# A change to a kernel

A Trainium2 kernel in raw Bass. Each change is traced through the code before it is run; then its result is given, and at the end why.

## The inputs

From the reference program:

~~~python
kernel_name = 'mk_early_fusion_d2_tok_img1024_r4_2afa81'
~~~

The reference program's inputs, by name, type and shape:

~~~text
x: float32 [8, 256, 256, 1]
txt: float32 [8, 32, 256]
L0_tok_Wa: float32 [1024, 1]
L0_tok_ba: float32 [1]
L0_tok_Wd1: float32 [3072, 3]
L0_tok_bd1: float32 [3]
L0_tok_Wd2: float32 [12288, 3]
L0_tok_bd2: float32 [3]
L0_tok_Wd3: float32 [49152, 3]
L0_tok_bd3: float32 [3]
L0_attn_Wq: float32 [256, 256]
L0_attn_bq: float32 [256]
L0_attn_Wk: float32 [256, 256]
L0_attn_bk: float32 [256]
L0_attn_Wv: float32 [256, 256]
L0_attn_bv: float32 [256]
L0_ffn_router_weight: float32 [8, 256]
L0_ffn_correction_bias: float32 [8]
L0_ffn_w_gate: float32 [8, 256, 128]
L0_ffn_w_up: float32 [8, 256, 128]
L0_ffn_w_down: float32 [8, 128, 256]
L0_ffn_sw_gate: float32 [256, 128]
L0_ffn_sw_up: float32 [256, 128]
L0_ffn_sw_down: float32 [128, 256]
L1_attn_Wq: float32 [256, 256]
L1_attn_bq: float32 [256]
L1_attn_Wk: float32 [64, 256]
L1_attn_bk: float32 [64]
L1_attn_Wv: float32 [64, 256]
L1_attn_bv: float32 [64]
L1_attn_Wo: float32 [256, 256]
L1_attn_bo: float32 [256]
L1_ffn_gate_w: float32 [8, 256]
L1_ffn_lb_bias: float32 [8]
L1_ffn_expert_gate_w: float32 [8, 128, 256]
L1_ffn_expert_up_w: float32 [8, 128, 256]
L1_ffn_expert_down_w: float32 [8, 256, 128]
L1_ffn_shared_gate_w: float32 [256, 256]
L1_ffn_shared_up_w: float32 [256, 256]
L1_ffn_shared_down_w: float32 [256, 256]
~~~

## The kernel

This version passes the check below. Parts that the changes do not touch are left out, as marked.

~~~python
from contextlib import ExitStack
import concourse.bass as bass
from concourse import mybir
ALU = mybir.AluOpType
ACT = mybir.ActivationFunctionType
AX_X = mybir.AxisListType.X
F32 = mybir.dt.float32
F32R = mybir.dt.float32r
ds = bass.ds
P = 128
IMGS = 8
RG = P // IMGS
SIDE = 256
D = 256
KC = D // P
ROWS = SIDE // RG
TXT_T = 2
NT = ROWS + TXT_T
TOK = NT * P
POS = TOK // IMGS
GT = 3
# ... lines 22 to 28 stand in the diff
NGQ, HPG, HD = 4, 4, 16
HQ = HPG * POS
KT = 96
NKT = POS // KT
CW = 384
NCH = NGQ * NKT * (HQ // CW)
NU = NCH // 2
NRA, NRB = 4, 5
NQB = 3
NS = NGQ * HQ // P
TILE, MROW = 64, 48
NSH = NS // 2
# ... lines 41 to 43 left out
WCOLS = {0: (9 * KC * P, 9 * KC * P, 9 * D), 1: (10 * KC * P, 10 * KC * P, 10 * D)}
# ... lines 45 to 54 left out
    def settle(self):
        self.eng.wait_ge(self.sem, self.base + self.n)
# ... lines 57 to 63 left out
def build(nc, A, out):
# ... lines 65 to 74 left out
    def keep(name, shape, dt=F32):
        size = 4
        for n in shape[1:]:
            size *= n
        t = at(name, shape, dt, top[0])
        top[0] += (size + 31) // 32 * 32
        return t
    h = keep("h", [P, NT, D])
    xTh = keep("xTh", [P, KC, TOK], F32R)
    xTl = keep("xTl", [P, KC, TOK], F32R)
    ident = keep("ident", [P, P])
    same_img = keep("same_img", [P, P])
    far_mask = keep("far_mask", [P, P])
    spread = keep("spread", [P, 2, P])
    halves = keep("halves", [P, 2])
    ones = keep("ones", [P, P])
    stats = keep("stats", [P, NT, 6])
# ... lines 92 to 99 stand in the diff
    bo1 = keep("bo1", [P, D])
    cb0 = keep("cb0", [P, NE])
    lb1 = keep("lb1", [P, NE])
    rw = [keep(f"rw{x}", [P, KC, NE]) for x in range(2)]
    rwh = [keep(f"rwh{x}", [P, KC, NE], F32R) for x in range(2)]
    rwl = [keep(f"rwl{x}", [P, KC, NE], F32R) for x in range(2)]
    cmb = keep("cmb", [P, NT, 10])
    R1 = top[0]
# ... lines 108 to 127 left out
    o[0] = max(o[0], R1 + 2 * 3 * 10 * D * 4 + 4 * sum(WCOLS[0]))
# ... lines 129 to 137 left out
    wb = [base0 + NT * D * 4]
# ... lines 139 to 141 left out
    assert wb[0] <= base0 + NT * D * 4 + 2 * KC * TOK * 4
# ... lines 143 to 161 left out
    W_raw, W_h, W_l = [], [], []
    assert wd0_at <= R1 + 2 * FW and R1 + 2 * FW + 4 * sum(WCOLS[0]) <= wd0_end
    for L in range(2):
        n = sum(WCOLS[L])
        h_, l_, r_ = ((0, 1, 2), (1, 2, 0))[L]
        W_h.append(at(f"W{L}h", [P, n], F32R, R1 + h_ * FW))
        W_l.append(at(f"W{L}l", [P, n], F32R, R1 + l_ * FW))
        W_raw.append(at(f"W{L}raw", [P, n], F32, R1 + r_ * FW))
    def w_part(t, L, part):
        ne = 9 + L
        a = sum(WCOLS[L][:part])
        v = t[:, a:a + WCOLS[L][part]]
# ... lines 174 to 176 left out
    sc = seq("sc", [P, NT, NE], cur=fk)
    sv = seq("sv", [P, NT, NE], cur=fk)
    ra = seq("ra", [P, NT, NE, NE], cur=fk)
    t1 = seq("t1", [P, NT, NE], cur=fk)
    t2 = seq("t2", [P, NT, NE], cur=fk)
    t3 = seq("t3", [P, NT, NE], cur=fk)
# ... lines 183 to 189 left out
    QS = [seq(f"QS{p}", [P, NGQ // 2 * HQ], F32R, cur=k1) for p in range(NQB)]
    KS = [seq(f"KS{p}", [P, NGQ // 2 * POS], F32R, cur=k1) for p in range(NQB)]
    PR = seq("PR", [P, (NRA + NRB) * 3, CW], cur=k1)
    VA = [seq(f"VA{p}", [P, NKT, NGQ, 32], cur=k1) for p in range(2)]
    qf = [seq(f"qf{p}", [P, 3, POS], cur=k1) for p in range(2)]
    qh = seq("qh", [P, 3, POS], F32R, cur=k1)
    ql = seq("ql", [P, 3, POS], F32R, cur=k1)
    MX = seq("MX", [P, 2, P], cur=k1)
    Mh = seq("Mh", [NSH, 2, P], F32R, cur=k1)
    Ml = seq("Ml", [NSH, 2, P], F32R, cur=k1)
    xn1 = at("xn1", [P, 2, GT, D], F32, k1[0])
    yr = [seq(f"yr{p}", [P, NGQ, POS], cur=k1) for p in range(3)]
    SW = NGQ * HPG * POS // P
    sm = seq("sm", [P, SW], cur=k1)
    rec = seq("rec", [P, SW], cur=k1)
    neg1 = at("neg1", [2, NGQ // 2 * POS], F32, k1[0])
# ... lines 206 to 208 left out
    recb = at("recb", [P, NGQ, POS], F32, ak[0])
    a1raw = seq("a1raw", [P, KC, 3 * P], cur=ak)
    lgT = seq("lgT", [NE, 2, GW], cur=ak)
    assert ak[0] - 4 * NGQ * POS >= max(k1[0], o[0], wk[0], hk[0])
# ... lines 213 to 217 left out
    PS = ctx.enter_context(nc.psum_tensor("PS", [P, 8, 512], F32))
    scrH = nc.dram_tensor("scrH", (IMGS, P, 3, POS), F32, kind="Internal").ap()
    scrL = nc.dram_tensor("scrL", (IMGS, P, 3, POS), F32, kind="Internal").ap()
    scrS = nc.dram_tensor("scrS", (IMGS, HPG, NGQ, POS), F32, kind="Internal").ap()
    scrR = nc.dram_tensor("scrR", (IMGS, HPG, NGQ, POS), F32, kind="Internal").ap()
    scrM = nc.dram_tensor("scrM", (IMGS, 2, NS, P), F32, kind="Internal").ap()
    S = {}
    def sem(name):
        if name not in S:
# ... lines 227 to 233 stand in the diff
        w_hi0 w_split0 w_hi1 w_split1
        e_const e_a1h e_a1 e_bo
        e_pr e_prev e_split e_out e_in0 e_in1 e_in2 e_in3 e_vt e_va e_s e_mx e_mT e_msplit e_mout e_min0 e_min1
        e_st e_exp e_avt e_yr e_so e_sums e_ro e_rb e_rec e_y e_yt e_sb e_yl e_hi3
        g_wo g_res""".split()
    for n in names:
        sem(n)
    for c in "cep":
        for n in ("xn", "T", "hi", "lo"):
            sem(f"{c}_{n}")
    for L in range(2):
        for n in ("lg", "lgT", "lgt", "st", "sig", "lraw", "tot", "sum", "cmb", "gu", "silu", "mul", "ah", "al", "dn", "acc"):
            sem(f"f{L}_{n}")
# ... lines 247 to 251 left out
    def img(t, i):
        return t.rearrange("p (j c) -> p j c", j=NT)[:, :, ds(i * RG, RG)]
    def stack_in(eng, i, a):
        eng.wait_ge(s["e_out"], 32 * (i + 1))
        wait(eng, s["e_st"], (i - 2) * NU)
        for n, src in enumerate((scrH, scrH, scrL)):
            r = TILE * a + n * HD
            eng.dma_start(QS[i % NQB][r:r + HD, :].bitcast(F32).rearrange("d (h q) -> d h q", h=8),
                         src[i, :, a, :].rearrange("(h d) q -> d h q", d=HD)).then_inc(s[f"e_in{a + 2 * (i % 2)}"], 16)
        for n, src in enumerate((scrH, scrL, scrH)):
            r = TILE * a + n * HD
            eng.dma_start(KS[i % NQB][r:r + HD, :].bitcast(F32).rearrange("d (g q) -> d g q", g=2),
                         src[i, a * 2 * HD:(a + 1) * 2 * HD, 2, :].rearrange("(g d) q -> d g q", d=HD)).then_inc(s[f"e_in{a + 2 * (i % 2)}"], 16)
    @block.sync
    def _(sp):
# ... lines 267 to 271 left out
        sp.dma_start(h[:, ROWS:NT, :], A["txt"]).then_inc(s["d_txt"], 16)
        sp.dma_start(spread[:, :, :], A["spread"]).then_inc(s["d_const"], 16)
        sp.dma_start(halves[:, :], A["halves"]).then_inc(s["d_const"], 16)
        sp.dma_start(lbias[:, :], A["lbias"].broadcast_to([P, 10])).then_inc(s["d_bias"], 16)
        sp.dma_start(qkv_raw[:, :, :, :], A["qkv0"]).then_inc(s["d_qkv"], 16)
        sp.dma_start(bqk0[:, :], A["bqk0"]).then_inc(s["d_small"], 16)
        sp.dma_start(bv0[:, :], A["bv0"].broadcast_to([P, D])).then_inc(s["d_small"], 16)
        sp.dma_start(bq1[:, :], A["bq1"]).then_inc(s["d_small"], 16)
        sp.dma_start(bo1[:, :], A["bo1"].broadcast_to([P, D])).then_inc(s["d_small"], 16)
        sp.dma_start(cb0[:, :], A["cb0"].broadcast_to([P, NE])).then_inc(s["d_small"], 16)
        sp.dma_start(lb1[:, :], A["lb1"].broadcast_to([P, NE])).then_inc(s["d_small"], 16)
# ... lines 283 to 287 left out
        sp.dma_start(W_raw[0][:, :], A["w0"]).then_inc(s["d_w0"], 16)
        def minus_ones(p):
            for a in range(2):
                r = TILE * a + MROW
                sp.dma_start(KS[p][r:r + 2, :].bitcast(F32), neg1[:, :]).then_inc(s["d_wo"], 16)
        def stack_out(i):
            sp.wait_ge(s["e_split"], 3 * (i + 1))
            sp.dma_start(scrH[i], qh[:, :, :].bitcast(F32)).then_inc(s["e_out"], 16)
            sp.dma_start(scrL[i], ql[:, :, :].bitcast(F32)).then_inc(s["e_out"], 16)
        def max_out(i, b):
            sp.wait_ge(s["e_msplit"], 2 * i + b + 1)
            for n, src in enumerate((Mh, Ml)):
                sp.dma_start(scrM[i, n, b * NSH:(b + 1) * NSH], src[:, b].bitcast(F32)).then_inc(s["e_mout"], 16)
        def max_in(i, b):
            sp.wait_ge(s["e_mout"], 32 * (2 * i + b + 1))
            for a in range(2):
# ... lines 304 to 331 stand in the diff
        with sp.Fori(0, NG) as g:
            sp.wait_ge(s["f1_acc"], 10 * (g + 1))
            sp.dma_start(out[:, ds(g * GT, GT), :], h[:, ds(g * GT, GT), :]).then_inc(s["d_out"], 16)
        sp.wait_ge(s["d_out"], 16 * NG)
    @block.gpsimd
# ... lines 337 to 348 stand in the diff
        pool.wait_ge(s["d_small"], 16 * 8)
        pool.wait_ge(s["qkv_hi"], 2)
        for L in range(2):
            nc.gpsimd.tensor_tensor(rwl[L][:, :, :], rw[L][:, :, :], rwh[L][:, :, :].bitcast(F32), ALU.subtract).then_inc(s["rw_split0"], 1)
        n0 = sum(WCOLS[0]) // NG
        def l0(i):
            pool.wait_ge(s["b_aqk"], 2 * i + 1)
            wait(pool, s["b_d2"], i)
# ... lines 357 to 363 left out
            nc.gpsimd.tensor_tensor(W_l[0][:, ds(i * n0, n0)], W_raw[0][:, ds(i * n0, n0)], W_h[0][:, ds(i * n0, n0)].bitcast(F32), ALU.subtract).then_inc(s["w_split0"], 1)
# ... lines 365 to 368 left out
        nc.gpsimd.tensor_tensor(a1l[:, :, :], a1raw[:, :, :], a1h[:, :, :].bitcast(F32), ALU.subtract).then_inc(s["e_a1"], 1)
        pool.wait_ge(s["f0_acc"], NG * 9)
        nc.gpsimd.memset(neg1[:, :], -1.0).then_inc(s["e_const"], 1)
        nc.gpsimd.memset(MX[:, :, :], 0.0).then_inc(s["e_const"], 1)
        def low_halves(i):
            for m in range(3):
# ... lines 375 to 377 left out
                nc.gpsimd.tensor_tensor(ql[:, m], qf[i % 2][:, m], qh[:, m].bitcast(F32), ALU.subtract).then_inc(s["e_split"], 1)
        low_halves(0)
        for p in range(2):
            own(nc.gpsimd.memset(VA[p][:, :, :, :], 0.0))
        own.settle()
        for p in range(2):
            own(nc.gpsimd.memset(VA[p][0:KT, :, 0::2, HD:HD + 1], 1.0))
            own(nc.gpsimd.memset(VA[p][0:KT, :, 1::2, 0:1], 1.0))
        own(nc.gpsimd.memset(recb[:, :, :], 0.0))
# ... lines 387 to 392 stand in the diff
            nc.gpsimd.tensor_tensor(recb[:, :, :], yr[i % 3][:, :, :], recb[:, :, :], ALU.mult).then_inc(s["e_y"], 1)
            pool.wait_ge(s["e_y"], i + 1)
            for q in range(NGQ // 2):
                nc.gpsimd.tensor_tensor(img(yT[:, q, :], i), recb[:, 2 * q, :].rearrange("p (j c) -> p j c", j=NT),
                                        recb[:, 2 * q + 1, :].rearrange("p (j c) -> p j c", j=NT), ALU.add).then_inc(s["e_yt"], 1)
        for it in range(1, IMGS + 3):
            if live(it, -1):
                low_halves(it + 1)
            if live(it, 4) and not last_image(it - 4):
                divide(it - 4)
            if 3 <= it < 6:
                for j in range((it - 3) * NG, (it - 2) * NG):
# ... lines 405 to 414 stand in the diff
    @block.scalar
    def _(act):
        A_ = nc.scalar.activation
        for j in range(NCK // 4):
            act.wait_ge(s["t_T"], j + 1)
            A_(detT[:, j * 4 * P:(j + 1) * 4 * P], PS[:, j % 6, :], ACT.Copy).then_inc(s["t_ev"], 1)
        act.wait_ge(s["d_qkv"], 16)
        A_(qkv_h[:, :, :, :], qkv_raw[:, :, :, :], ACT.Copy).then_inc(s["qkv_hi"], 1)
        act.wait_ge(s["d_small"], 16 * 8)
        A_(rwh[0][:, :, :], rw[0][:, :, :], ACT.Copy)
        A_(rwh[1][:, :, :], rw[1][:, :, :], ACT.Copy).then_inc(s["qkv_hi"], 1)
        act.wait_ge(s["wex_in"], 1)
        A_(wex[:, 0:9], wex[:, 0:9], ACT.Exp)
        A_(wex[:, 9:10], lg[:, 9:10], ACT.Exp, scale=-1.0).then_inc(s["wex_ready"], 1)
        act.wait_ge(s["wts_ready"], 1)
        for n in (2, 1, 0):
            c = 3 * (2 - n) + 2
            A_(dsc[n][:, :, :], det[n][:, 2], ACT.Copy, scale=wts[:, c:c + 1]).then_inc(s["dsc_ready"], 1)
        roots = [0]
        def std(a, n):
            roots[0] += 1
            act.wait_ge(s["var_ready"], roots[0])
            A_(rstd[:, a:a + n], mt[:, 0, a:a + n], ACT.Sqrt).then_inc(s["std_ready"], 1)
        std(0, GT)
        n0 = sum(WCOLS[0]) // NG
        def ln_hi(i):
            act.wait_ge(s["b_T"], i + 1)
            wait(act, s["b_v"], i)
            A_(xwh[:, :, :].rearrange("p k (t c) -> p t k c", t=GT), group_ps(2).rearrange("p t (k c) -> p t k c", k=KC), ACT.Copy).then_inc(s["b_hi"], 1)
        def l0(i, prev, cur, nxt):
            if cur:
                wait(act, s["b_qs"], i)
                act.wait_ge(s["b_dqk"], 2 * i + 1)
                A_(qsq[:, :, :], qT[:, :, :], ACT.Square).then_inc(s["b_aqk"], 1)
            if prev:
                act.wait_ge(s["b_pt"], i)
                wait(act, s["b_av"], i - 1)
                A_(PT[:, :, :], PS[:, 7, 0:GW].rearrange("p (t c) -> p t c", t=GT), ACT.Copy).then_inc(s["b_ptev"], 1)
            if cur:
                act.wait_ge(s["b_dqk"], 2 * i + 2)
                A_(ksq[:, :, :], km2[:, :, :], ACT.Square, scale=0.5).then_inc(s["b_aqk"], 1)
                act.wait_ge(s["b_v"], i + 1)
                wait(act, s["b_av"], i)
                A_(v_sb[:, :, :], group_ps(4), ACT.Copy).then_inc(s["b_vev"], 1)
            if nxt:
                ln_hi(i + 1)
            if cur:
                if isinstance(i, int) and i == 0:
                    act.wait_ge(s["d_w0"], 16)
                A_(W_h[0][:, ds(i * n0, n0)], W_raw[0][:, ds(i * n0, n0)], ACT.Copy).then_inc(s["w_hi0"], 1)
# ... lines 465 to 467 left out
                for t in range(GT):
                    ins = A_(Pm[:, t], dm[:, t], ACT.Exp, bias=hb[:, t:t + 1], scale=-0.5, accum_out=rs[:, t:t + 1])
                ins.then_inc(s["b_exp"], 1)
        ln_hi(0)
        std(GT, REST)
# ... lines 473 to 477 left out
        std(0, REST)
        def high(c, g, bank):
            act.wait_ge(s[f"{c}_T"], g + 1)
            A_(xTh[:, :, ds(g * GW, GW)].rearrange("p k (t c) -> p t k c", t=GT), group_ps(bank).rearrange("p t (k c) -> p t k c", k=KC), ACT.Copy).then_inc(s[f"{c}_hi"], 1)
        def logits(L, g, b, bank):
            act.wait_ge(s[f"f{L}_lg"], g + 1)
            A_(lgT[:, b], PS[0:NE, bank, 0:GW], ACT.Copy).then_inc(s[f"f{L}_lgT"], 1)
        def prep(c, off, L=None):
            for g in range(NG):
                high(c, g, g % 2 * 2 + off)
                if g == 1:
                    std(REST, GT)
                if L is not None and g:
                    logits(L, g - 1, (g - 1) % 2, 6)
            if L is not None:
                logits(L, NG - 1, 1, 6)
        def sigmoid(L, bank):
            if L == 0:
                act.wait_ge(s["f0_lgt"], NG)
                A_(sc[:, :, :], PS[:, bank, 0:NT * NE].rearrange("p (j e) -> p j e", e=NE), ACT.Sigmoid).then_inc(s["f0_sig"], 1)
            else:
                act.wait_ge(s["f1_lraw"], 1)
                A_(sc[:, :, :], sc[:, :, :], ACT.Sigmoid).then_inc(s["f1_sig"], 1)
        def experts(L, gu):
            ne = 9 + L
            def body(r):
                for k in range(gu * ne):
# ... lines 505 to 507 left out
                    A_(sg[:, b], PS[:, b, 0:GW], ACT.Silu).then_inc(s[f"f{L}_silu"], 1)
                    act.wait_ge(s[f"f{L}_mul"], n + 1)
                    wait(act, s[f"f{L}_dn"], n - 1)
                    A_(ah[:, b], aa[:, b], ACT.Copy).then_inc(s[f"f{L}_ah"], 1)
# ... lines 512 to 516 left out
        A_(a1h[:, :, :], a1raw[:, :, :], ACT.Copy).then_inc(s["e_a1h"], 1)
# ... lines 518 to 520 left out
        std(0, REST)
# ... lines 522 to 525 left out
        def high_part(i, m):
# ... lines 527 to 529 left out
            A_(qh[:, m], qf[i % 2][:, m], ACT.Copy).then_inc(s["e_hi3"], 1)
        def turn(it):
            for U in range(NU):
                for k, n in y_at(U - 1):
                    if live(it, k):
                        y_raw(it - k, n)
                if U - 1 == VT_U and live(it, 1):
                    i = it - 1
                    if i == 0:
                        act.wait_ge(s["e_const"], 3)
                    act.wait_ge(s["e_vt"], i + 1)
                    wait(act, s["e_avt"], (i - 1) * NAV)
                    for kt in range(NKT):
                        ins = A_(VA[i % 2][0:KT, kt, :, :].rearrange("p (a x) (b d) -> p a (x b) d", x=2, b=2)[:, :, 0:4:3, :],
                                 PS[0:KT, 7, kt * P + 64:kt * P + P].rearrange("p (a b d) -> p a b d", a=2, b=2), ACT.Copy)
                    ins.then_inc(s["e_va"], 1)
                if live(it, 2):
# ... lines 547 to 554 left out
                    A_(PR[0:KT, ca:cb + 1:cb - ca, :], PS[0:KT, b:b + 2, 0:CW], ACT.Exp).then_inc(s["e_exp"], 1)
                if U - 1 in PR_U and live(it, -1) and it > 0:
                    high_part(it + 1, PR_U.index(U - 1))
                if live(it, 3) and not last_image(it - 3):
                    i = it - 3
                    if U in SUM_U:
                        b = SUM_U.index(U)
# ... lines 562 to 571 left out
                if live(it, 4) and not last_image(it - 4) and U in RB_U and it < IMGS + 2:
                    inverses_in(it - 4, RB_U.index(U))
            if it == IMGS + 1:
                for n in range(len(RB_U)):
                    inverses_in(IMGS - 2, n)
        def inverses_in(i, n):
            hh, b = divmod(n, 2)
# ... lines 579 to 581 left out
            r = 32 * hh + HD * b
            act.dma_start(recb[r:r + HD, b::2, :], scrR[i, hh, b::2].unsqueeze(0).broadcast_to([HD, NGQ // 2, POS])).then_inc(s["e_rb"], 16)
        def y_raw(i, n):
            act.wait_ge(s["e_avt"], NAV * i + NKT * (n + 1))
            wait(act, s["e_y"], i - 2)
            A_(yr[i % 3][:, Y_G[n]], PS[:, 6, 0:POS], ACT.Copy).then_inc(s["e_yr"], 1)
        for m in range(3):
            high_part(0, m)
        stack_in(act, 0, 1)
        for m in range(3):
            high_part(1, m)
# ... lines 593 to 608 stand in the diff
    def _(dve):
        V = nc.vector
        own = Own(dve, s["dve_own"])
        roots = [0]
        def moments(a, n):
            z = slice(a, a + n)
            me, mo = stats[:, z, 1], stats[:, z, 4]
            own(V.tensor_tensor(mt[:, 0, z], me, mo, ALU.add))
            own(V.tensor_tensor(mt[:, 1, z], me, mo, ALU.subtract))
            own(V.tensor_tensor(mt[:, 2, z], stats[:, z, 2], stats[:, z, 5], ALU.add))
            own.settle()
            own(V.tensor_scalar(mv[:, z, 0], mt[:, 0, z], 0.5, None, ALU.mult))
            own(V.scalar_tensor_tensor(out=mt[:, 3, z], in0=mt[:, 1, z], scalar=0.25, in1=mt[:, 1, z], op0=ALU.mult, op1=ALU.mult))
            own.settle()
            own(V.scalar_tensor_tensor(out=mv[:, z, 1], in0=mt[:, 2, z], scalar=1.0 / D, in1=mt[:, 3, z], op0=ALU.mult, op1=ALU.add))
            own.settle()
            V.tensor_scalar(mt[:, 0, z], mv[:, z, 1], LN_EPS, None, ALU.add).then_inc(s["var_ready"], 1)
        def invert(a, n):
            roots[0] += 1
            dve.wait_ge(s["std_ready"], roots[0])
            own(V.reciprocal(rstd[:, a:a + n], rstd[:, a:a + n]))
            own.settle()
        src = x_in[:, :, :]
        for n in range(NLV):
            sv4 = src.rearrange("p r (c t) -> p r c t", t=2)
            for a in range(2 if n == 0 else 1):
                z = slice(a * ROWS // 2, (a + 1) * ROWS // 2) if n == 0 else slice(None)
# ... lines 636 to 638 left out
                own(V.tensor_tensor(hi[n][:, z, :], sv4[:, z, :, 0], sv4[:, z, :, 1], ALU.subtract))
# ... lines 640 to 642 left out
            V.tensor_tensor(det[n][:, 0], lv[:, :, 0, :], lv[:, :, 1, :], ALU.subtract).then_inc(s["t_det"], 1)
            V.tensor_tensor(det[n][:, 1], hv[:, :, 0, :], hv[:, :, 1, :], ALU.add).then_inc(s["t_det"], 1)
            V.tensor_tensor(det[n][:, 2], hv[:, :, 0, :], hv[:, :, 1, :], ALU.subtract).then_inc(s["t_det"], 1)
# ... lines 646 to 653 left out
        own(V.tensor_tensor(dmul[:, :, :], PS[:, 6, 0:10 * RG].rearrange("p (n r) -> p n r", r=RG),
                            wT[:, WT_C - RG:WT_C].unsqueeze(1).broadcast_to([P, 10, RG]), ALU.mult))
# ... lines 656 to 666 left out
        V.tensor_tensor(e3, l3, wmx[:, :].unsqueeze(2).broadcast_to([P, 3, 3]), ALU.subtract).then_inc(s["wex_in"], 1)
# ... lines 668 to 680 left out
        for n in (2, 1, 0):
# ... lines 682 to 686 left out
            own(V.scalar_tensor_tensor(out=lv[:, :, 1, :], in0=det[n][:, 0], scalar=wts[:, c:c + 1], in1=u, op0=ALU.mult, op1=ALU.subtract, reverse1=True))
            dve.wait_ge(s["dsc_ready"], 3 - n)
            own(V.scalar_tensor_tensor(out=hv[:, :, 0, :], in0=det[n][:, 1], scalar=wts[:, c + 1:c + 2], in1=dsc[n][:, :, :], op0=ALU.mult, op1=ALU.add))
            own(V.scalar_tensor_tensor(out=hv[:, :, 1, :], in0=det[n][:, 1], scalar=wts[:, c + 1:c + 2], in1=dsc[n][:, :, :], op0=ALU.mult, op1=ALU.subtract))
# ... lines 691 to 694 left out
            own(V.tensor_tensor(dv[:, :, :, 1], lo[n][:, :, :], hi[n][:, :, :], ALU.subtract))
# ... lines 696 to 712 left out
        def ln_lo(i):
            dve.wait_ge(s["b_hi"], i + 1)
            V.tensor_tensor(xwl[:, :, :].rearrange("p k (t c) -> p t k c", t=GT), group_ps(2).rearrange("p t (k c) -> p t k c", k=KC),
                            xwh[:, :, :].rearrange("p k (t c) -> p t k c", t=GT).bitcast(F32), ALU.subtract).then_inc(s["b_x"], 1)
# ... lines 717 to 778 left out
        def low(c, g, bank):
            dve.wait_ge(s[f"{c}_hi"], g + 1)
            V.tensor_tensor(xTl[:, :, ds(g * GW, GW)].rearrange("p k (t c) -> p t k c", t=GT), group_ps(bank).rearrange("p t (k c) -> p t k c", k=KC),
                            xTh[:, :, ds(g * GW, GW)].rearrange("p k (t c) -> p t k c", t=GT).bitcast(F32), ALU.subtract).then_inc(s[f"{c}_lo"], 1)
# ... lines 783 to 789 left out
        def bias_logits():
            dve.wait_ge(s["f1_lgt"], NG)
            V.tensor_tensor(sc[:, :, :], PS[:, 7, 0:NT * NE].rearrange("p (j e) -> p j e", e=NE),
                            lb1[:, :].unsqueeze(1).broadcast_to([P, NT, NE]), ALU.add).then_inc(s["f1_lraw"], 1)
# ... lines 794 to 852 left out
        def average():
# ... lines 854 to 860 left out
            own(V.tensor_tensor(cmb[:, :, 0:NE], t2[:, :, :], t1[:, 2:3, :].broadcast_to([P, NT, NE]), ALU.mult))
            own.settle()
        def experts(L, gu, before_last=None):
# ... lines 864 to 870 left out
            def low(n, k):
                b = k % 2
                dve.wait_ge(s[f"f{L}_ah"], n + 1)
                wait(dve, s[f"f{L}_dn"], n - 1)
                V.tensor_tensor(al[:, b], aa[:, b], ah[:, b].bitcast(F32), ALU.subtract).then_inc(s[f"f{L}_al"], 1)
# ... lines 876 to 887 left out
            def body(r, first=False):
                for k in range(per):
# ... lines 890 to 895 left out
                    low(n, k)
# ... lines 897 to 911 left out
        def ahead(c, buf):
            invert(0, REST)
# ... lines 914 to 918 left out
        moments(REST, GT)
        prep("c", xnc, 2)
        def before_last():
            dve.wait_ge(s["f0_st"], REST)
            moments(0, REST)
# ... lines 924 to 928 left out
        moments(REST, GT)
        prep("e", xn1, 0)
        def query_rows(i, m):
            dve.wait_ge(s["e_pr"], 3 * i + m + 1)
            wait(dve, s["e_split"], 3 * (i - 1))
            if m == 2:
                wait(dve, s["e_vt"], i - 1)
            V.tensor_scalar(qf[i % 2][:, m], PS[:, project_bank(i, m), 0:POS], bq1[:, m:m + 1], (0.25, 0.25, 1.0)[m], ALU.add, ALU.mult).then_inc(s["e_prev"], 1)
        def turn(it):
            for U in range(NU):
                k, c = s_at(U)
                if live(it, k):
                    i, hf = it - k, c // (NSH // 2)
                    dve.wait_ge(s["e_s"], NSH * i + c + 1)
                    if i == 0 and c == 0:
                        dve.wait_ge(s["e_const"], 2)
                    if c % (NSH // 2) == 0:
                        wait(dve, s["e_mT"], 2 * i - 1 + hf)
                    b, z = max_bank(it, c), c % (NSH // 2)
# ... lines 948 to 955 stand in the diff
                    own.settle()
                    V.tensor_tensor(Ml[:, b], PS[0:NSH, 7, 0:P], Mh[:, b].bitcast(F32), ALU.subtract).then_inc(s["e_msplit"], 1)
                if U == REC_U and live(it, 3) and not last_image(it - 3):
                    i = it - 3
                    dve.wait_ge(s["e_sums"], 16 * (i + 1))
                    wait(dve, s["e_ro"], 16 * i)
                    V.reciprocal(rec[:, :], sm[:, :]).then_inc(s["e_rec"], 1)
                for n in last_at(it, U):
                    g = Y_G[n]
                    b = (qf[0][:, 0], qf[0][:, 1], qf[0][:, 2], qf[1][:, 0])[g]
                    if n == 0:
                        dve.wait_ge(s["e_split"], 3 * IMGS)
                    dve.wait_ge(s["e_sb"], n + 1)
                    own(V.reciprocal(b, PS[:, 7, 0:POS]))
                    own.settle()
                    dve.wait_ge(s["e_yr"], NGQ * (IMGS - 1) + n + 1)
                    V.scalar_tensor_tensor(out=b, in0=yr[(IMGS - 1) % 3][:, g], scalar=halves[:, g % 2:g % 2 + 1], in1=b, op0=ALU.mult, op1=ALU.mult)\
                        .then_inc(s["e_yl"], 1)
                    if g % 2:
                        a = (qf[0][:, 0], qf[0][:, 2])[g // 2]
                        dve.wait_ge(s["e_yl"], n + 1 + g // 2)
                        V.tensor_tensor(img(yT[:, g // 2, :], IMGS - 1), a.rearrange("p (j c) -> p j c", j=NT), b.rearrange("p (j c) -> p j c", j=NT), ALU.add)\
# ... lines 978 to 984 stand in the diff
        def residual(g):
            z = slice(g * GT, g * GT + GT)
            dve.wait_ge(s["g_wo"], g + 1)
            V.tensor_tensor(h[:, z, :], group_ps(2 * (g % 3)), h[:, z, :], ALU.add).then_inc(s["g_res"], 1)
# ... lines 989 to 1017 stand in the diff
    def _(pe):
        M = nc.tensor.matmul
        def split3(out_, pairs, start=True, stop=True):
            n = len(pairs)
            for c, (wh, wl, xh, xl) in enumerate(pairs):
                M(out_, wh, xh, start=(start and c == 0), stop=False)
                M(out_, wl, xh, start=False, stop=False)
                ins = M(out_, wh, xl, start=False, stop=(stop and c == n - 1))
            return ins
        def warm_up(n):
            for _ in range(n):
                M(PS[:, 6, 0:GW].rearrange("p (t c) -> p t c", t=GT), ones[:, :], same_img[:, :].unsqueeze(1).broadcast_to([P, GT, P]), start=True, stop=True)
        def det_transposes(j):
# ... lines 1031 to 1033 left out
            n0, n1 = sizes[0] // P, sizes[1] // P
            for c in range(4 * j, 4 * j + 4):
                at_ = flat[0][:, c * P:c * P + P] if c < n0 else flat[1][:, (c - n0) * P:(c - n0) * P + P] if c < n0 + n1 \
                    else flat[2][:, (c - n0 - n1) * P:(c - n0 - n1) * P + P]
                ins = nc.tensor.transpose(PS[:, j % 6, c % 4 * P:c % 4 * P + P], at_, ident[:, :])
            ins.then_inc(s["t_T"], 1)
        def det_dots(j):
            pe.wait_ge(s["t_ev"], j + 1)
            n0, n1 = sizes[0] // P, sizes[1] // P
            for c in range(4 * j, 4 * j + 4):
                a, first, last = (96, 0, n0 - 1) if c < n0 else (48, n0, n0 + n1 - 1) if c < n0 + n1 else (0, n0 + n1, n0 + n1 + 1)
                ins = M(PS[:, 6, a:a + 48], detT[:, c * P:c * P + P], wT[:, c * 48:c * 48 + 48], start=(c == first), stop=(c == last))
            if j == NCK // 4 - 1:
                ins = M(PS[:, 6, 144:144 + RG], detT[:, (NCK - 1) * P:NCK * P], wT[:, NCK * 48:NCK * 48 + RG], start=True, stop=True)
# ... lines 1048 to 1060 left out
        M(PS[:, 7, 0:10], same_img[:, :], lg[:, :], start=True, stop=True).then_inc(s["dots_sum"], 1)
# ... lines 1062 to 1069 left out
        def l0(i, prev, cur, nxt):
# ... lines 1071 to 1088 left out
            if prev:
# ... lines 1090 to 1093 left out
                for t in range(GT):
                    ins = M(PS[:, t // 2, (t % 2) * D:(t % 2) * D + D], PT[:, t], v_sb[:, t], start=True, stop=True)
# ... lines 1096 to 1098 left out
            if cur:
                pe.wait_ge(s["b_qs"], i + 1)
                wait(pe, s["b_dm"], i)
                for t in range(GT):
                    o_ = PS[:, 6, t * P:t * P + P]
                    c = slice(t * P, t * P + P)
                    M(o_, ones[:, :], ks[:, c], start=True, stop=False)
                    M(o_, qs[:, c], ones[:, :], start=False, stop=False)
                    M(o_, qT[:, 0, c], km2[:, 0, c], start=False, stop=False)
                    ins = M(o_, qT[:, 1, c], km2[:, 1, c], start=False, stop=True)
                ins.then_inc(s["b_d2"], 1)
        pe.wait_ge(s["qkv_split"], 1)
        pe.wait_ge(s["const_pool"], 3)
# ... lines 1112 to 1160 left out
        def experts(L, gu):
            ne = 9 + L
            per = gu * ne
            Gh, Gl = w_part(W_h[L], L, 0), w_part(W_l[L], L, 0)
            Uh, Ul = w_part(W_h[L], L, 1), w_part(W_l[L], L, 1)
            Dh, Dl = w_part(W_h[L], L, 2), w_part(W_l[L], L, 2)
            def gate_up(n, g, e, k):
                b = k % 2
                wait(pe, s[f"f{L}_mul"], n - 1)
                xs = [(xTh[:, c, ds(g * GW, GW)], xTl[:, c, ds(g * GW, GW)]) for c in range(KC)]
                split3(PS[:, b, 0:GW], [(Gh[:, e, c], Gl[:, e, c], *xs[c]) for c in range(KC)])
                split3(PS[:, 2 + b, 0:GW], [(Uh[:, e, c], Ul[:, e, c], *xs[c]) for c in range(KC)]).then_inc(s[f"f{L}_gu"], 1)
            def down(n, e, k):
# ... lines 1174 to 1176 left out
                for t in range(GT):
                    c = slice(t * P, t * P + P)
                    ins = split3(PS[:, 4 + 2 * b + t // 2, (t % 2) * D:(t % 2) * D + D], [(ah[:, b, c], al[:, b, c], Dh[:, e], Dl[:, e])])
                ins.then_inc(s[f"f{L}_dn"], 1)
            def body(r, first=False):
                for k in range(per):
                    n = r * per + k
                    gate_up(n, r * gu + k // ne, k % ne, k)
                    if L == 1 and first and k == 2:
                        pe.wait_ge(s["f1_tot"], 1)
                        M(PS[:, 7, 0:2 * NE], ones[:, :], tot[:, :], start=True, stop=True).then_inc(s["f1_sum"], 1)
# ... lines 1188 to 1198 left out
        last = [None]
        def wait_misc():
            if last[0] is not None:
                wait(pe, s[last[0][0]], last[0][1])
        def project(i, m):
            bank = project_bank(i, m)
            if i > 1:
                wait_misc()
                last[0] = ("e_prev", 3 * i + m + 1)
            split3(PS[:, bank, 0:POS].rearrange("p (j c) -> p j c", j=NT),
                   [(a1h[:, k, m * P:m * P + P], a1l[:, k, m * P:m * P + P], img(xTh[:, k, :], i), img(xTl[:, k, :], i)) for k in range(KC)]).then_inc(s["e_pr"], 1)
        def scores(i, U):
            g, kt, cc = U // 9, U % 9 // 3, U % 3
            for a in range(2):
                r = slice(TILE * a, TILE * a + MROW + 2)
                ins = M(PS[0:KT, 2 * (U % 2) + a, 0:CW], KS[i % NQB][r, g * POS + kt * KT:g * POS + kt * KT + KT],
                        QS[i % NQB][r, g * HQ + cc * CW:g * HQ + cc * CW + CW], start=True, stop=True, tile_position=(TILE * a, 0))
            ins.then_inc(s["e_st"], 1)
        def row_scores(i, c, bank):
            g = c // (NSH // 2)
            for a in range(2):
                r = slice(TILE * a, TILE * a + MROW)
                ins = M(PS[:, bank + a, 0:POS], QS[i % NQB][r, c * P:c * P + P], KS[i % NQB][r, g * POS:g * POS + POS],
                        start=True, stop=True, tile_position=(TILE * a, 0))
            ins.then_inc(s["e_s"], 1)
        def values(i, n, kt):
            half, a = n // 2, n % 2
            G = i * NU // 3 + half * NKT + kt
# ... lines 1227 to 1242 stand in the diff
                        pe.wait_ge(s["e_min0"], 32 * (i + 1))
                        if it == 2:
                            pe.wait_ge(s["d_wo"], 16 * (1 + 2 * NQB))
                            pe.wait_ge(s["e_mx"], NSH + S_LEAD)
                    if U == NU // 2:
                        pe.wait_ge(s["e_min1"], 32 * (i + 1))
                    wait(pe, s["e_exp"], i * NU + U - 1)
                    scores(i, U)
                k, c = s_at(U)
                if live(it, k):
# ... lines 1253 to 1258 left out
                    wait(pe, s["e_mx"], NSH * i + c - (1 if early(it) else 0))
                    row_scores(i, c, max_bank(it, c))
                for k, n, kt in av_at(U):
                    if live(it, k):
                        values(it - k, n, kt)
                if U in PR_U and live(it, -1) and it > 0:
                    project(it + 1, PR_U.index(U))
                if U == VT_U and live(it, 1):
                    pe.wait_ge(s["e_prev"], 3 * it)
                    wait_misc()
                    for kt in range(NKT):
                        ins = nc.tensor.transpose(PS[0:KT, 7, kt * P:kt * P + P], qf[(it - 1) % 2][:, 2, kt * KT:kt * KT + KT], ident[:, :])
                    ins.then_inc(s["e_vt"], 1)
                    last[0] = ("e_va", it)
                for n in last_at(it, U):
                    pe.wait_ge(s["e_yr"], NGQ * (IMGS - 1) + n + 1)
                    if n:
                        pe.wait_ge(s["e_yl"], n)
# ... lines 1277 to 1288 stand in the diff
        for m in range(6):
            project(m // 3, m % 3)
# ... lines 1291 to 1297 stand in the diff
        pe.wait_ge(s["e_yl"], NGQ + 2)
        def out_project(g):
            wait(pe, s["g_res"], g - 2)
            for t in range(GT):
                j = g * GT + t
                b = 2 * (g % 3) + t // 2
                for q in range(NGQ // 2):
                    ins = M(PS[:, b, (t % 2) * D:(t % 2) * D + D], yT[:, q, j * P:j * P + P], wo[:, q, :], start=(q == 0), stop=(q == NGQ // 2 - 1))
# ... lines 1306 to 1319 stand in the diff
            if g + 2 < NG:
                late_transposes(g + 2)
            if g:
                router_back(1, g - 1, (g - 1) % 2, 7)
        router_back(1, NG - 1, 1, 7)
# ... lines 1325 to 1341 stand in the diff
    return [(k, n) for k, n, kt in av_at(U) if kt == NKT - 1]
def ring_at(G, a):
    return 3 * (NRA + G % NRB if a else G % NRA)
def values_done(G, a):
    i, z = divmod(G, 2 * NKT)
    return i * NAV + z // NKT * 2 * NKT + a * NKT + z % NKT + 1
def last_image(i):
    return i == IMGS - 1
def last_at(it, U):
    if it < IMGS + 1:
# ... lines 1352 to 1359 left out
def live(it, back):
    return 0 <= it - back < IMGS
def kernel(x, txt, L0_tok_Wa, L0_tok_ba, L0_tok_Wd1, L0_tok_bd1, L0_tok_Wd2, L0_tok_bd2, L0_tok_Wd3, L0_tok_bd3,
# ... lines 1363 to 1374 left out
    arr["txt"] = f(txt).reshape(IMGS, TXT_T, RG, D).transpose(0, 2, 1, 3).reshape(P, TXT_T, D)
# ... lines 1376 to 1383 left out
    last = np.concatenate([np.zeros((P - half, RG), np.float32), wa], 0)
    arr["wT"] = np.concatenate([cols, last, (np.arange(P)[:, None] % RG == np.arange(RG)[None, :]).astype(np.float32)], 1)
# ... lines 1386 to 1410 left out
    two = lambda w: w.reshape(2, P, D)
# ... lines 1412 to 1418 left out
    ins, A = {}, {}
# ... lines 1420 to 1423 left out
    out = nc.dram_tensor("out_tokens", (P, NT, D), F32, kind="ExternalOutput").ap()
    build(nc, A, out)
    got = run_bass_kernel_spmd(nc, [ins], core_ids=[0]).results[0]["out_tokens"]
    y = np.asarray(got).reshape(IMGS, RG, NT, D)
    image = y[:, :, :ROWS].reshape(IMGS, SIDE, D)
    text = y[:, :, ROWS:].transpose(0, 2, 1, 3).reshape(IMGS, TXT_T * RG, D)
    return np.concatenate([image, text], 1)
~~~

## The check

Each version is built for the chip and then run in the instruction-level simulator with its race detector on. The run must end, and the outputs must be finite and agree with the reference within bounds. A version can fail by a data race, a semaphore race, a deadlock, NaN or inf, wrong values, a read of memory that it has not written, or a refusal by the build. The simulator fills memory that was never written with NaN and refuses most reads of bytes that still belong to an earlier tile.

## Change 1, to the kernel above

~~~diff
--- before.py
+++ after.py
@@ -22,7 +22,7 @@
 NG = NT // GT
 GW = GT * P
 REST = NT - GT
-HALF = NT // 2
+NPW = 4
 NE = 8
 LN_EPS = 1e-5
 BIG = 3.0e38
@@ -92,8 +92,7 @@
     mv = keep("mv", [P, NT, 2])
     mt = keep("mt", [P, 4, NT])
     rstd = keep("rstd", [P, NT])
-    nmr = keep("nmr", [P, NT])
-    minus_half = keep("minus_half", [P, 1])
+    unit = keep("unit", [P, 1])
     bqk0 = keep("bqk0", [P, 4])
     bv0 = keep("bv0", [P, D])
     bq1 = keep("bq1", [P, 3])
@@ -227,7 +226,7 @@
             S[name] = ctx.enter_context(nc.semaphore(name))
         return S[name]
     names = """d_x0 d_x1 t_det t_T t_ev t_acc d_txt d_const d_wd d_bias d_qkv d_small d_w0 d_w1 d_a1 d_wo d_out
-        dve_own act_own pool_own var_ready std_ready rstd_ready
+        dve_own act_own pool_own var_ready std_ready
         dots_ready dots_sum wex_in wex_ready wts_ready dsc_ready img_done
         const_pool qkv_hi qkv_split rw_split0 rw_split1
         b_xn b_T b_hi b_x b_qk b_dqk b_aqk b_qs b_hb b_v b_vev b_d2 b_dm b_exp b_pt b_ptev b_av b_res
@@ -304,28 +303,26 @@
                 r, c = TILE * a + MROW, b * NSH + a * (NSH // 2)
                 sp.dma_start(QS[i % NQB][r:r + 2, b * HQ:(b + 1) * HQ].bitcast(F32),
                              scrM[i, :, c:c + NSH // 2].rearrange("n c r -> n (c r)")).then_inc(s[f"e_min{b}"], 16)
+        sp.wait_ge(s["e_const"], 2)
+        for p in range(NQB):
+            minus_ones(p)
         stack_out(0)
         stack_in(sp, 0, 0)
         stack_out(1)
-        sp.wait_ge(s["e_const"], 2)
-        for p in range(NQB):
-            minus_ones(p)
-        stack_in(sp, 1, 0)
-        stack_in(sp, 1, 1)
-        for it in range(1, IMGS + 1):
-            max_out(it - 1, 0)
-            max_in(it - 1, 0)
-            if live(it, -1) and it > 1:
-                stack_out(it + 1)
-            max_out(it - 1, 1)
-            if live(it, -1) and it > 1:
-                stack_in(sp, it + 1, 0)
-            max_in(it - 1, 1)
-            if it == 1:
-                stack_out(it + 1)
-                stack_in(sp, it + 1, 0)
-            if live(it, -1):
-                stack_in(sp, it + 1, 1)
+        for a in range(2):
+            stack_in(sp, 1, a)
+        for it in range(1, IMGS + 2):
+            if live(it, 0) and it > 1:
+                stack_out(it)
+            if live(it, 2):
+                max_out(it - 2, 1)
+                max_in(it - 2, 1)
+            if live(it, 0) and it > 1:
+                for a in range(2):
+                    stack_in(sp, it, a)
+            if live(it, 1):
+                max_out(it - 1, 0)
+                max_in(it - 1, 0)
         sp.wait_ge(s["e_st"], NU * IMGS)
         sp.wait_ge(s["e_rb"], 16 * 2 * HPG * (IMGS - 1))
         sp.dma_start(W_raw[1][:, :], A["w1"]).then_inc(s["d_w1"], 16)
@@ -337,12 +334,8 @@
     def _(pool):
         own = Own(pool, s["pool_own"])
         nc.gpsimd.memset(ones[:, :], 1.0).then_inc(s["const_pool"], 1)
-        nc.gpsimd.memset(minus_half[:, :], -0.5).then_inc(s["const_pool"], 1)
+        nc.gpsimd.memset(unit[:, :], 1.0).then_inc(s["const_pool"], 1)
         nc.gpsimd.memset(cmb[:, :, :], 1.0).then_inc(s["const_pool"], 1)
-        def root(g):
-            z = slice(g * HALF, (g + 1) * HALF)
-            pool.wait_ge(s["var_ready"], 6 + g + 1)
-            nc.gpsimd.tensor_tensor(rstd[:, z], mt[:, 0, z], minus_half[:, 0:1].broadcast_to([P, HALF]), ALU.pow).then_inc(s["rstd_ready"], 1)
         pool.wait_ge(s["const_pool"], 3)
         pool.wait_ge(s["qkv_hi"], 1)
         nc.gpsimd.tensor_tensor(qkv_l[:, :, :, :], qkv_raw[:, :, :, :], qkv_h[:, :, :, :].bitcast(F32), ALU.subtract).then_inc(s["qkv_split"], 1)
@@ -387,6 +380,9 @@
         own.settle()
         pool.sem_inc(s["e_const"], 1)
         low_halves(1)
+        pool.wait_ge(s["e_split"], 6)
+        nc.gpsimd.memset(PR[KT:P, :, :], 0.0).then_inc(s["e_const"], 1)
+        pool.wait_ge(s["e_const"], 4)
         pool.wait_ge(s["e_xn"], NG)
         def divide(i):
             pool.wait_ge(s["e_rb"], 16 * 2 * HPG * (i + 1))
@@ -405,10 +401,7 @@
                     nc.gpsimd.tensor_tensor(h[:, j, :], h[:, j, :], bo1[:, :], ALU.add).then_inc(s["e_bo"], 1)
         pool.wait_ge(s["e_yl"], NGQ + 2)
         n1 = sum(WCOLS[1]) // NG
-        root(0)
-        for g in range(NG):
-            if g == 2:
-                root(1)
+        for g in range(NPW):
             z = slice(g * n1, g * n1 + n1)
             pool.wait_ge(s["w_hi1"], g + 1)
             nc.gpsimd.tensor_tensor(W_l[1][:, z], W_raw[1][:, z], W_h[1][:, z].bitcast(F32), ALU.subtract).then_inc(s["w_split1"], 1)
@@ -593,16 +586,17 @@
         for it in range(1, IMGS + 3):
             turn(it)
         n1 = sum(WCOLS[1]) // NG
+        A_(unit[:, :], unit[:, :], ACT.Sqrt)
         act.wait_ge(s["d_w1"], 16)
-        for g in range(NG + 2):
-            for c in ((0, 1, 2), (3,), (4,), (5,), (), (), (), ())[g]:
-                z = slice(c * n1, c * n1 + n1)
-                A_(W_h[1][:, z], W_raw[1][:, z], ACT.Copy).then_inc(s["w_hi1"], 1)
+        for c in range(NG):
+            z = slice(c * n1, c * n1 + n1)
+            A_(W_h[1][:, z], W_raw[1][:, z], ACT.Copy).then_inc(s["w_hi1"], 1)
+        std(0, NT)
+        for g in range(NG + 1):
             if g < NG:
                 high("p", g, 2 * (g % 3))
             if g:
-                if g <= NG:
-                    logits(1, g - 1, (g - 1) % 2, 6)
+                logits(1, g - 1, (g - 1) % 2, 6)
         sigmoid(1, 7)
         experts(1, 3)
     @block.vector
@@ -948,8 +942,7 @@
                     V.tensor_reduce(MX[:, hf, z:z + NSH // 2 + 1:NSH // 2], PS[:, b:b + 2, 0:POS], AX_X, ALU.max).then_inc(s["e_mx"], 1)
                 if U in PR_U and live(it, -1) and it > 0:
                     query_rows(it + 1, PR_U.index(U))
-                if U in MT_U and live(it, 1):
-                    i, b = it - 1, MT_U.index(U)
+                for i, b in maxima_at(it, U):
                     dve.wait_ge(s["e_mT"], 2 * i + b + 1)
                     wait(dve, s["e_mout"], 32 * (2 * i + b - 1))
                     own(V.tensor_copy(Mh[:, b], PS[0:NSH, 7, 0:P]))
@@ -978,7 +971,7 @@
                             .then_inc(s["e_yl"], 1)
         for m in range(6):
             query_rows(m // 3, m % 3)
-        for it in range(IMGS + 3):
+        for it in range(1, IMGS + 3):
             turn(it)
         dve.wait_ge(s["e_bo"], NT)
         dve.wait_ge(s["e_pr"], 3 * IMGS)
@@ -989,29 +982,27 @@
             dve.wait_ge(s["g_res"], g + 1)
             for t in range(GT):
                 own(bn(g * GT + t, h[:, g * GT + t, :]))
-        def half_moments(n):
-            own.settle()
-            moments(n * HALF, HALF)
+        def low_weights(c):
+            z = slice(c * n1, c * n1 + n1)
+            dve.wait_ge(s["w_hi1"], c + 1)
+            V.tensor_tensor(W_l[1][:, z], W_raw[1][:, z], W_h[1][:, z].bitcast(F32), ALU.subtract).then_inc(s["w_split1"], 1)
         def ready_rows(g):
-            dve.wait_ge(s["rstd_ready"], g // (NG // 2) + 1)
             wait(dve, s["p_T"], g - 1)
             xn_("p", g, xnp[:, g % 2])
-        for g in range(NG // 2):
+        for g in range(NG):
             residual(g)
-        half_moments(0)
-        residual(3)
+        own.settle()
+        moments(0, NT)
+        n1 = sum(WCOLS[1]) // NG
+        for c in range(NPW, NG):
+            low_weights(c)
+        invert(0, NT)
         ready_rows(0)
-        residual(4)
         ready_rows(1)
-        low("p", 0, 0)
-        residual(5)
-        half_moments(1)
-        ready_rows(2)
-        low("p", 1, 2)
-        for g in range(3, NG):
-            ready_rows(g)
-            low("p", g - 1, 2 * ((g - 1) % 3))
-        low("p", NG - 1, 2 * ((NG - 1) % 3))
+        for g in range(NG):
+            low("p", g, 2 * (g % 3))
+            if g + 2 < NG:
+                ready_rows(g + 2)
         bias_logits()
         experts(1, 3)
     @block.tensor
@@ -1227,16 +1218,21 @@
             pe.wait_ge(s["e_exp"], 3 * G + 3)
             if n == 0 and kt == 0:
                 pe.wait_ge(s["e_va"], i + 1)
+                pe.wait_ge(s["e_const"], 4)
             if kt == 0:
                 wait(pe, s["e_yr"], NGQ * i + n)
             c0 = ring_at(G, a)
             for hh in range(HPG):
-                ins = M(PS[32 * hh:32 * hh + 32, 6, 0:POS], VA[i % 2][0:KT, kt, Y_G[n], :],
-                        PR[0:KT, c0:c0 + 3, :].rearrange("p c w -> p (c w)")[:, hh * POS:hh * POS + POS],
+                ins = M(PS[32 * hh:32 * hh + 32, 6, 0:POS], VA[i % 2][:, kt, Y_G[n], :],
+                        PR[:, c0:c0 + 3, :].rearrange("p c w -> p (c w)")[:, hh * POS:hh * POS + POS],
                         start=(kt == 0), stop=(kt == NKT - 1), tile_position=(0, 32 * hh))
             ins.then_inc(s["e_avt"], 1)
+        def keep_busy(n):
+            for _ in range(n):
+                M(PS[:, 6, POS:512], xTh[:, 0, 0:P], xTh[:, 1, 0:512 - POS], start=True, stop=True)
         def turn(it):
             for U in range(NU):
+                keep_busy(busy_at(it, U))
                 if live(it, 2):
                     i = it - 2
                     if U == 0:
@@ -1277,12 +1273,11 @@
                     else:
                         wait_misc()
                     M(PS[:, 7, 0:POS], spread[:, Y_G[n] % 2], yr[(IMGS - 1) % 3][:, Y_G[n]], start=True, stop=True).then_inc(s["e_sb"], 1)
-                if U in MT_U and live(it, 1):
-                    b = MT_U.index(U)
-                    pe.wait_ge(s["e_mx"], NSH * (it - 1) + NSH // 2 * (b + 1))
+                for i, b in maxima_at(it, U):
+                    pe.wait_ge(s["e_mx"], NSH * i + NSH // 2 * (b + 1))
                     wait_misc()
                     nc.tensor.transpose(PS[:, 7, 0:P], MX[:, b], ident[:, :]).then_inc(s["e_mT"], 1)
-                    last[0] = ("e_msplit", 2 * (it - 1) + b + 1)
+                    last[0] = ("e_msplit", 2 * i + b + 1)
         pe.wait_ge(s["e_a1"], 1)
         pe.wait_ge(s["e_lo"], NG)
         pe.wait_ge(s["e_hi"], NG)
@@ -1291,7 +1286,7 @@
         pe.wait_ge(s["e_prev"], 6)
         warm_up(WARM)
         last[0] = ("e_prev", 6)
-        for it in range(IMGS + 3):
+        for it in range(1, IMGS + 3):
             turn(it)
         warm_up(3)
         pe.wait_ge(s["e_yt"], NGQ // 2 * (IMGS - 1))
@@ -1306,14 +1301,14 @@
             ins.then_inc(s["g_wo"], 1)
         def late_transposes(g):
             if g < 3:
-                pe.wait_ge(s["g_res"], g + 4)
+                pe.wait_ge(s["g_res"], NG)
             else:
                 pe.wait_ge(s["p_lo"], g - 2)
             transpose_group("p", g, xnp[:, g % 2], 2 * (g % 3))
-        for g in range(NG - 1):
+        for g in range(NG):
             out_project(g)
+        warm_up(WARM_P)
         late_transposes(0)
-        out_project(NG - 1)
         late_transposes(1)
         for g in range(NG):
             router(1, "p", g, 6)
@@ -1325,17 +1320,24 @@
         pe.wait_ge(s["w_split1"], NG)
         experts(1, 3)
     ctx.close()
-PR_U = [0, 4, 9]
+PR_U = [7, 12, 16]
 VT_U = 8
-MT_U = [5, 13]
+MT_U = [11, 3]
 SUM_U, SM_U, REC_U, RO_U, RB_U = [9, 10], 14, 16, 17, list(range(4, 12))
-S_LEAD = 6
-WARM = 8
+WARM_P = 12
+S_LEAD = -2
+WARM = 16
 Y_G = [0, 2, 1, 3]
-AV_U = [10, 11, 12, 14, 15, 16, 19, 20, 21, 23, 24, 25]
+AV_U = [9, 10, 11, 13, 14, 15, 18, 19, 20, 22, 23, 24]
 def s_at(U):
     c = S_LEAD + U
-    return (1, c) if c < NSH else (0, c - NSH)
+    return (1, c) if c >= 0 else (2, c + NSH)
+def maxima_at(it, U):
+    return [(it - 1 - b, b) for b in range(2) if MT_U[b] == U and live(it, 1 + b)]
+def busy_at(it, U):
+    if it == 1 or (it == 2 and U < AV_U[0]):
+        return 4
+    return 0
 def av_at(U):
     return [(k, m // NKT, m % NKT) for k in (3, 2) for m in range(NAV) if AV_U[m] == U + (k - 2) * NU]
 def y_at(U):
~~~

### Trace

1. Hunks in order.
 - Constants: `HALF` goes, `NPW = 4` comes.
 - `keep`: `nmr` and `minus_half` go, `unit` [P,1] comes; semaphore `rstd_ready` goes.
 - sync: `minus_ones` moves ahead of `stack_out(0)`; the DMA loop is reordered (`e_out`, `e_in*`, `e_mout`, `e_min*`).
 - gpsimd: `root` goes; `PR[KT:P]` is zeroed with a fourth `e_const`; it writes 4 of 6 `W_l[1]` pieces.
 - scalar: a `unit` Sqrt, all `W_h[1]` pieces first, then `std(0, NT)`.
 - vector: `maxima_at`, turns from 1, `low_weights`, one `moments(0, NT)` plus `invert`.
 - tensor: values with K=128, `keep_busy` on bank 6, `maxima_at`, `late_transposes`, `WARM_P`.
 - Schedule: `PR_U`, `MT_U`, `S_LEAD`, `AV_U`, `s_at`, `busy_at`.

2. Numbers: POS=288, NG=6, NU=18, NSH=18, NAV=12, NT=18. `s_at` gives c=U-2: in turn `it`, U=2..17 serve image it-1 with c=0..15, and U=0,1 serve image it-2 with c=16,17. Image 0 has c=0..15 in turn 1 and 16,17 in turn 2. Image 7 ends in turn 9. All 18 rows occur once, so dropping turn 0 loses nothing (`project` also asked `it > 0`).

3. Is `pe.wait_ge(s["e_mx"], NSH + S_LEAD)` reachable? It is 16 at turn 2, U=0, and exactly c=0..15 were issued in turn 1. It also drains every early bank before `scores` writes banks 0-3. The bodies of `early` and `max_bank` are left out.

4. Maxima. Half 0 (c=0..8) ends at U=10 and is transposed at U=11 in turn i+1. Half 1 ends at U=1 of turn i+2 and is transposed at U=3. The waits are 18i+9 and 18i+18. The `e_mT` order is 2i+1, 2i+2, then image i+1's first at U=11 of turn i+2, so the numbering holds. Is MX overwritten early? c=0 waits 2i-1 and c=9 waits 2i, which are the previous image's transposes of the same half. `Mh` reuse waits `e_mout` 32*(2i+b-1), again the same half of the previous image.

5. Sync queue by hand. it=1: `max_out(0,0)`, `max_in(0,0)`. it=2: `stack_out(2)`, `max_out(0,1)`, `max_in(0,1)`, `stack_in(2,*)`, `max_out(1,0)`, `max_in(1,0)`. it=8: (6,1), (7,0). it=9: (7,1). Does `stack_out(it)` block the `e_min1` that the PE needs at U=9? It waits `e_split` 3(it+1), fed by turn it-1 (projects at U=7,12,16; high parts at 8,13,17, all inside 18 slots). No cycle. `e_min0` for turn it comes from sync iteration it-1, whose transpose is at U=11 of turn it-1.

6. Slot reuse: `stack_in(3)` writes QS[0] after `e_st` 18, so image 0's scores are over, and its last row scores precede the last of them. `e_in` is shared by images i and i+2. The i+2 DMAs follow `max_out(i,1)`, thus turn i+2 U=3, after image i's row scores began. `stack_out(i+1)` is issued only after `stack_in(i)` waited the full `e_out`, so no DMA counts mix, which matters since partial increments of 16 carry no meaning.

7. Earlier `minus_ones`: it needs `neg1`, written after `f0_acc` 54, and `e_const` 2 covers the neg1 and MX memsets. KS rows 48-49 and 112-113 are not touched by `stack_in` (0-47, 64-111). The PE still waits `d_wo` 16*7.

8. Query rows. `project(it+1,0)` at U=7 precedes VT at U=8, and both use the qf slot (it-1)%2. Does the DVE spoil VT's input? m=0 is written, VT reads m=2; m=2 comes at U=16 and waits `e_vt` >= it, exactly VT of image it-1. Bank 7 is handed on through `last`: U=7 e_prev, U=8 e_va, U=11 e_msplit, U=12 e_prev. ACT evacuates VT at U=9.

9. Values ring. a=0 has 4 slots, a=1 has 5. Exp of G=4 at U=12 needs G=0,a=0 (slot 9); G=5 at 15 needs G=1,a=0 (10) and G=0,a=1 (13); G=8 at 24 needs (19) and (22); G=10 at 30 needs (27) and (24). All are issued earlier. Value waits: slot 9 asks `e_exp` 3, slot 20 asks 18. Bank 6: `y_raw` at 12, 16, 21, 25 precedes the next groups at 13, 18, 22, 27. The slots of `last_at` are left out; values only moved one or two slots earlier, so its waits are not made harder.

10. K=128: are rows 96-127 defined? `VA[p][:, :, :, :]` is memset to zero and ACT writes only 0:KT. `PR[KT:P, :, :]` is memset to zero, and ACT's Exp writes 0:KT. The PE waits `e_const` 4: neg1, MX, `sem_inc`, PR. Start partition 96 with 32 rows is legal. PR's bytes belonged to the first expert phase, which `f0_acc` 54 ended; xn1 lies past Ml. Product rows are 0*0, so no NaN.

11. `keep_busy` writes bank 6 columns 288..511 with start. Could ACT read bank 6 then? A matmul beside a read of the same bank and quadrant is a collision, as the Trainium skill's PSUM page says. `busy_at` is nonzero only in turn 1 and turn 2 with U<9; the first values are at turn 2 U=9, the first `y_raw` later. Its start also clears written-bits only before any group opens. xTh is complete by `e_hi` NG. 224 columns fit.

12. Tail. The six residuals run; the PE asks g_res g-2, so no cycle. `own.settle()`, then `moments(0, NT)` gives var_ready 7 (the removed `root` used 6 + g + 1, so six came before); the ACT stds printed are also six, so `std` is seventh. The DVE invert count is partly left out but pairs with it. ACT's pieces need no DVE result, so no deadlock with `low_weights`.

13. W pieces: 6*1280 columns. Pool writes 0..3, DVE 4,5; `w_split1` is awaited only at the total 6. Does the DVE's W_l tail overwrite qf, qh or ql in use? The last qf uses led to `e_yl`/`e_yt`, which the PE awaited before `g_wo`, which the DVE awaited; `w_hi1` follows `d_w1`, after all stack DMAs. W_h over PR: ACT's last `y_raw` waited every `e_avt`. Pieces 4,5 of W_h come sooner than before; the homes of yT and wo are left out, but yT is alive beside PR and cannot share its bytes.

14. `late_transposes(g<3)` waits g_res 6, so banks 0-5 are free. `WARM_P` on bank 6 follows `e_yl`, hence `e_yr`. Then DVE low(0), ready(2), low(1)… against PE T0, T1, router 0, T2 runs without a cycle. `unit` was written before Pool's later signals that ACT awaited, so the Sqrt reads 1.0.

15. No failure is found. The riskiest new access is the 128-row read of PR and VA, closed by `pe.wait_ge(s["e_const"], 4)`; next is the bank 6 filler, closed by `busy_at`. The left-out `early`, `last_at` and some addresses keep a remainder of doubt. The forecast is a pass.

Verdict before the run: it passes the check (chance of passing: 83 in 100).

### Result

The version passed the check.

## Why change 1 passed

A near version failed with a data race:

~~~text
RaceCondition: Serialization hazard (Pool instruction with Q7 core 6 writing SBUF partitions 96-111 then Pool instruction with Q7 core 0 writing SBUF partitions 96-111): the earlier instruction is Pool instruction #63 and engine Pool is only synchronized with Pool instructions through #60 when the current instruction issues; two Q7 cores both reading, or both writing, the same 16 SBUF partitions at the same time can corrupt data and hang the Pool engine (seen on trn2 hardware). Make the Pool engine wait for the earlier instruction's completion before it issues the current one.
Earlier instruction:
[cut]
~~~

From that version to this one:

~~~diff
--- before.py
+++ after.py
@@ -381,5 +381,7 @@
         pool.sem_inc(s["e_const"], 1)
         low_halves(1)
+        pool.wait_ge(s["e_split"], 6)
         nc.gpsimd.memset(PR[KT:P, :, :], 0.0).then_inc(s["e_const"], 1)
+        pool.wait_ge(s["e_const"], 4)
         pool.wait_ge(s["e_xn"], NG)
         def divide(i):
@@ -1336,5 +1338,5 @@
     if it == 1 or (it == 2 and U < AV_U[0]):
         return 4
-    return 5 if U in (3, 8, 17) and it < IMGS + 2 else 0
+    return 0
 def av_at(U):
     return [(k, m // NKT, m % NKT) for k in (3, 2) for m in range(NAV) if AV_U[m] == U + (k - 2) * NU]
~~~

The riskiest new line for the Pool queue is `nc.gpsimd.memset(PR[KT:P, :, :], 0.0)`. Its operand starts at partition 96, so Q7 core 0 writes 96-111. The `ql[:, m]` subtractions of `low_halves(1)` just before it start at partition 0, so core 6 writes 96-111. `pool.wait_ge(s["e_split"], 6)` closes this: two calls of `low_halves` give 2 * 3 = 6 increments, each on its own subtraction.

The near version lacked that wait. The message names Pool instruction #63 with core 6, then core 0 on the same partitions, with Pool synchronised only through #60. #63 is likely the third subtraction of `low_halves(1)` and the later instruction the memset.

The rule that two Q7 cores must not both read or both write the same 16 partitions at once comes from the message; the Trainium skill's GPSIMD page says that consecutive Pool instructions are no barrier between cores, and warns of stale reads across cores, not of this case. The second added wait, `pool.wait_ge(s["e_const"], 4)`, orders the memset before the subtractions of `low_halves(2)`, again from partition 0. No run shows that wait alone. The edit to `busy_at` touches only PE fillers, which the message does not mention.

On a chip. No chip run of this version is shown, and a pass in the simulator leaves that open.

The trace in hindsight. The forecast was right, but no step decided the riskiest point. Step 10 found `PR[KT:P]` legal and initialised, and checked the PE's wait on `e_const` 4. It never asked which Q7 core serves partition 96 beside the subtractions before and after, nor cited the two Pool waits; step 15 ranked the PE's read first.

Step 9 is false in "only moved one or two slots earlier": all twelve entries of `AV_U` moved by exactly one.

Steps 3, 9 and 12 lean on left-out lines (`early`, `max_bank`, part of `last_at`, some inverts), and step 13's placing of yT is a guess. The pass settles these doubts for the simulator only.

To carry over. When a change adds a Pool instruction whose operand starts at another partition than its neighbours' operands, map the Q7 cores from each start partition and look for a Pool wait on completion both before and after it.
